# A change to a kernel

A Trainium2 kernel in Tile. Each change is traced through the code before it is run; then its result is given, and at the end why.

## The inputs

From the reference program:

~~~python
kernel_name = 'mk_decoder_postln_d4_seqx_r8_b645d0'
~~~

The reference program's inputs, by name, type and shape:

~~~text
x: float32 [4, 512, 128]
ctx_1024: float32 [4, 154, 128]
mask_BxSxS2_ik1: int32 [4, 512, 154]
mask_Bx1xSxS2_bk1: bool [4, 1, 512, 154]
L0_attn_Wq: float32 [128, 128]
L0_attn_bq: float32 [128]
L0_attn_Wk: float32 [128, 128]
L0_attn_bk: float32 [128]
L0_attn_Wv: float32 [128, 128]
L0_attn_bv: float32 [128]
L0_attn_Wo: float32 [128, 128]
L0_attn_bo: float32 [128]
L0_xattn_Wq: float32 [128, 128]
L0_xattn_bq: float32 [128]
L0_xattn_Wk: float32 [128, 128]
L0_xattn_bk: float32 [128]
L0_xattn_Wv: float32 [128, 128]
L0_xattn_bv: float32 [128]
L0_xattn_gamma: float32 [128]
L0_xattn_beta: float32 [128]
L0_ffn_w1_w: float32 [512, 128]
L0_ffn_w1_s: float32 [512]
L0_ffn_w2_w: float32 [512, 128]
L0_ffn_w2_s: float32 [512]
L0_ffn_h1_w: float32 [512, 512]
L0_ffn_h1_s: float32 [512]
L0_ffn_h2_w: float32 [512, 512]
L0_ffn_h2_s: float32 [512]
L0_ffn_w3_w: float32 [128, 512]
L0_ffn_w3_s: float32 [128]
L1_attn_W_in: float32 [128, 512]
L1_attn_conv_w: float32 [256, 4]
L1_attn_conv_b: float32 [256]
L1_attn_W_x: float32 [256, 40]
L1_attn_W_dt: float32 [8, 256]
L1_attn_b_dt: float32 [256]
L1_attn_A_log: float32 [256, 16]
L1_attn_D: float32 [256]
L1_attn_W_out: float32 [256, 128]
L1_xattn_Wq: float32 [128, 128]
L1_xattn_bq: float32 [128]
L1_xattn_Wk: float32 [128, 128]
L1_xattn_bk: float32 [128]
L1_xattn_Wv: float32 [128, 128]
L1_xattn_bv: float32 [128]
L1_xattn_Wo: float32 [128, 128]
L1_xattn_bo: float32 [128]
L1_ffn_w_q: float32 [128, 512]
L1_ffn_w_k: float32 [128, 512]
L1_ffn_w_gate: float32 [128, 64]
L1_ffn_value_experts: float32 [8, 8, 128, 64]
L1_ffn_output_experts: float32 [8, 8, 64, 128]
L2_attn_w_q: float32 [128, 1024]
L2_attn_w_kv: float32 [128, 1024]
L2_attn_w_o: float32 [1024, 128]
L2_attn_k_weights: float32 [1, 16, 1, 64]
L2_xattn_Wq: float32 [128, 128]
L2_xattn_bq: float32 [128]
L2_xattn_Wk: float32 [128, 128]
L2_xattn_bk: float32 [128]
L2_xattn_Wv: float32 [128, 128]
L2_xattn_bv: float32 [128]
L2_xattn_Wo: float32 [128, 128]
L2_xattn_bo: float32 [128]
L2_ffn_dw_kernel: float32 [128, 1, 3]
L2_ffn_dw_bias: float32 [128]
L2_ffn_pw_w: float32 [128, 128]
L2_ffn_pw_b: float32 [128]
L2_ffn_router_w: float32 [8, 128]
L2_ffn_router_b: float32 [8]
L2_ffn_expert_w: float32 [8, 128, 128]
L2_ffn_expert_b: float32 [8, 128]
L2_ffn_out_w: float32 [128, 128]
L2_ffn_out_b: float32 [128]
L2_ffn_norm_w: float32 [128]
L2_ffn_ff_down_w: float32 [32, 128]
L2_ffn_ff_down_b: float32 [32]
L2_ffn_ff_up_w: float32 [128, 32]
L2_ffn_ff_up_b: float32 [128]
L3_attn_W_down: float32 [128, 128]
L3_attn_tokeys: float32 [16, 8, 8]
L3_attn_toqueries: float32 [16, 8, 8]
L3_attn_tovalues: float32 [16, 8, 8]
L3_attn_W_unify: float32 [128, 128]
L3_attn_b_unify: float32 [128]
L3_xattn_Wq: float32 [128, 128]
L3_xattn_Wk: float32 [128, 128]
L3_xattn_Wv: float32 [128, 128]
L3_xattn_Wo: float32 [128, 128]
L3_ffn_shared_gate: float32 [128, 352]
L3_ffn_shared_up: float32 [128, 352]
L3_ffn_shared_down: float32 [352, 128]
L3_ffn_routed_gate: float32 [7, 128, 352]
L3_ffn_routed_up: float32 [7, 128, 352]
L3_ffn_routed_down: float32 [7, 352, 128]
L3_ffn_Wr: float32 [128, 7]
L3_ffn_routing_bias: float32 [7]
~~~

## The kernel

This version passes the check below. Parts that the changes do not touch are left out, as marked.

~~~python
# ... lines 1 to 4 stand in the diff
from concourse import mybir
from concourse._compat import with_exitstack
from concourse.masks import make_causal_mask, make_identity
F32 = mybir.dt.float32
BF16 = mybir.dt.bfloat16
U8 = mybir.dt.uint8
I32 = mybir.dt.int32
AF = mybir.ActivationFunctionType
# ... lines 13 to 16 left out
P = 128
B, S, D = 4, 512, 128
NT = S // P
H, DK = 16, 8
KC = 154
KR = KC - P
# ... lines 23 to 95 left out
        for at in (0, 64, 96):
# ... lines 97 to 107 left out
        return dict(wq=p["w_q"], wk=p["w_k"], wg=p["w_gate"], ve=ve, oe=oe)
    if name in ("L1_ffn", "L2_attn"):
        return dict(wq=p["w_q"], wkv=p["w_kv"], kw=_cols(p["k_weights"]), wo=_fold(p["w_o"]))
# ... lines 111 to 132 left out
        return dict(wr=p["Wr"], rb=_rows(p["routing_bias"]), gate=gate, up=up, dn=dn)
# ... lines 134 to 141 left out
def decoder_kernel(ctx: ExitStack, tc: tile.TileContext, x, ctxT, mask1, mask3, packs, offsets, out, layers):
# ... lines 143 to 147 left out
    small = ctx.enter_context(tc.tile_pool(name="small", bufs=6))
# ... lines 149 to 158 left out
    for name, bufs in (("s", 2), ("y", 1), ("v", 1)):
# ... lines 160 to 166 left out
        at = next_of("s")
        return bank[at].tile([P, 2, 512], F32, tag=at, name=name)
    def psum_pair(name):
        at = next_of("p")
# ... lines 171 to 175 left out
        at = next_of("t")
        return bank[at].tile(list(shape), dtype, tag=at, name=name)
    def psum_a(name, dtype=F32):
        at = next_of("a")
        return bank[at].tile([P, 512], dtype, tag=at, name=name)
    def psum_v(name, at="v"):
        return bank[at].tile([P, 512], F32, tag=at, name=name)
    xres = xpool.tile([P, B * NT, D], F32, tag="x", name="x_in")
    def load_x(b):
        nc.sync.dma_start(xres[:, b * NT : (b + 1) * NT, :], x[b].rearrange("(t p) d -> p t d", p=P))
    weights = {}
    def load_weights(i):
        name = layers[i]
        n = packs[name].shape[1]
        large = name.endswith("ffn")
        w = wpool.tile([P, WMAX[large]], F32, tag=f"w{large}", name=f"w_{name}", bufs=1 if large else 2)
        for at in range(0, n, 2048):
# ... lines 193 to 198 stand in the diff
        load_x(b)
    ctx_sb = const.tile([P, B, KC], F32, name="ctx_sb")
    mk3 = const.tile([P, B * NT, KC], U8, name="mk3")
    mk1 = const.tile([P, B * NT, KC], U8, name="mk1")
    nc.sync.dma_start(ctx_sb, ctxT.rearrange("b d k -> d b k"))
    nc.sync.dma_start(mk3, mask3.rearrange("b o (t p) k -> p (b o t) k", p=P))
    def load_mask1(side):
        with tc.tile_pool(name="mask_raw", bufs=1, side=side) as mp:
            raw = mp.tile([P, B * NT, KC], I32, name="raw")
# ... lines 208 to 229 left out
    for i, (_, shift, _) in enumerate(LOG1P_T):
# ... lines 231 to 246 left out
        rs = small.tile([P, n], F32, tag=f"rs{tag}", name=f"rs{tag}")
# ... lines 248 to 267 left out
    READY, TAIL, PIECE = "ready", "tail", "piece"
# ... lines 269 to 271 left out
        def take(self, kind, bufs=2):
# ... lines 273 to 275 left out
        def leave(self, n=None):
            for _ in range(len(self.open) if n is None else n):
                self.open.pop().close()
# ... lines 279 to 285 left out
    def copy_of(dst, raw, scales, bias, j):
        if bias is None:
            nc.gpsimd.tensor_scalar(dst[:, j, :], raw, scales[:, j : j + 1], None, ALU.mult)
        else:
            nc.gpsimd.tensor_scalar(
                dst[:, j, :], raw, scales[:, j : j + 1], bias[:, j : j + 1], ALU.mult, ALU.add
            )
# ... lines 293 to 317 left out
    def out_pieces(b, o, w, keep, cur, new, last, split=False):
        oT = keep.tile([P, S], F32, tag="oT", name="oT", bufs=1)
        ys = keep.tile([P, NT, D], F32, tag="ys", name="ys", bufs=1)
        xb = []
        def turn_over():
            pt = psum_a("ptO")
            for t in range(NT):
                nc.tensor.transpose(pt[:, t * P : (t + 1) * P], o[:, t].rearrange("p h d -> p (h d)"), ident)
            nc.scalar.copy(oT, pt)
            if "bo" in w:
                xb.append(with_bias(b, w["bo"], keep, cur))
            else:
                xb.append(cur["x"][:, b * NT : (b + 1) * NT, :])
# ... lines 331 to 338 left out
    def finish_pieces(b, ys, new, last, split=False):
        xs = new["x"][:, b * NT : (b + 1) * NT, :]
        stats = []
        def norm():
            if split:
                applied(xs, ys, NT, *stats)
            else:
                normed(xs, ys, NT, "f")
            if last:
                nc.sync.dma_start(out[b].rearrange("(t p) d -> p t d", p=P), xs)
        def turn_over():
            if not last:
                transposed4(new["xT"][:, b, :], xs)
        return [lambda: stats.extend(ln_stats(ys, NT, "f")), norm, turn_over] if split else [norm, turn_over]
    class Agenda(dict):
        def add(self, step, pieces):
            for f in pieces:
                self.setdefault(step, []).append(f)
                step += 1
        def run(self, step):
            for f in self.pop(step, []):
                f()
        def rest(self):
            while self:
                for f in self.pop(min(self)):
# ... lines 364 to 387 stand in the diff
            src, pieces = source(b)
            m = made[b] = {
                "qT": pool.tile([P, 4, S], F32, tag="qT", name="qT"),
                "kT": pool.tile([P, 4, S], F32, tag="kT", name="kT"),
                "v": vbuf[b % 2],
                "o": keep.tile([P, NT, H, DK], F32, tag="o", name="o", bufs=1),
            }
            def values():
# ... lines 396 to 402 left out
                if "bv" in w:
                    bv = w["bv"].rearrange("p (h d) -> p h d", h=H)[:, None, :, :].to_broadcast([P, NT, H, DK])
# ... lines 405 to 407 left out
            def queries():
                m["q"] = projected(w["wq"], src, S, pool, "q_raw")
                copy_of(m["qT"], m["q"], q_scales, bqs, 0)
            def keys():
# ... lines 412 to 417 stand in the diff
            at = [(t - 12, pieces[:-1]), (t - 10, pieces[-1:]), (t - 8, [queries, keys]), (t - 2, [values])]
            return at + [(t - 8 + 4 * j, [lambda j=j: copies(j)]) for j in range(1, 4)]
        def first(a, gp):
            n, qt = divmod(a, NT)
            b, j = divmod(n, 4)
            m, nm = made[b], nmbuf[j]
            sc = psum2("sc")
            for r in range(2):
                at = 32 * (2 * gp + r)
                nc.tensor.matmul(
                    sc[:, r, :], lhsT=m["qT"][at : at + ALL_ROWS, j, qt * P : (qt + 1) * P],
                    rhs=m["kT"][at : at + ALL_ROWS, j, :], start=True, stop=True,
                )
            return lambda: nc.vector.tensor_reduce(
                nm[:, qt, 2 * gp : 2 * gp + 2, _slot(j)], sc, AX.X, ALU.max, negate=True
            )
        weights_of, work = {}, []
        def second(s, gp):
            n, kt = divmod(s, NT)
            b, j = divmod(n, 4)
            m = made[b]
            sts = []
            for r in range(2):
                at = 32 * (2 * gp + r)
                st = psum_a("st")
                nc.tensor.matmul(
                    st, lhsT=m["kT"][at : at + ALL_ROWS, j, kt * P : (kt + 1) * P],
                    rhs=m["qT"][at : at + ALL_ROWS, j, :], start=True, stop=True,
                )
                sts.append(st)
            def exps():
                for r, st in enumerate(sts):
                    pT = work[0].tile([P, S], F32, tag="pT", name="pT", bufs=12)
                    nc.scalar.activation(pT, st, AF.Exp)
                    weights_of[s, 2 * gp + r] = pT
            return exps
# ... lines 454 to 480 left out
        def step(s):
            a, v = s + LEAD, s - LAG
            for h in range(2):
                red = first(a, h) if a < steps else None
                exps = second(s, 1 - h) if 0 <= s < steps else None
                if red:
                    red()
                if exps:
                    exps()
                if 0 <= v < steps:
                    sums(v, h)
                if h == 0:
                    if a >= NT and a % NT == 0 and a <= steps:
                        n = a // NT - 1
# ... lines 495 to 500 stand in the diff
                f()
                yield PIECE
        for s in range(-LEAD, 0):
            step(s)
            yield PIECE
            for f in agenda.pop(s, []):
                f()
                yield PIECE
        yield READY
        work.append(room.take("work"))
        for s in range(steps + LAG):
            if s % 16 == 4 and s // 16 + 1 < B:
                for at, fs in prepare(s // 16 + 1):
# ... lines 514 to 519 stand in the diff
        room.leave()
    def l0_attn(w, cur, new, last, room):
        keep, pool = room.take("keep"), room.take("early")
        cos = w["cos"].rearrange("p (t d) -> p t d", t=NT)
        sin = w["sin"].rearrange("p (t d) -> p t d", t=NT)
        half = D // 2
        def source(b):
            xs = cur["x"][:, b * NT : (b + 1) * NT, :]
            x1, x2 = xs[:, :, :half], xs[:, :, half:]
            rx = pool.tile([P, NT, D], F32, tag="rx", name="rx", bufs=1)
            rxT = pool.tile([P, S], F32, tag="rxT", name="rxT", bufs=1)
            def turned():
                tmp = pool.tile([P, 2, NT, half], F32, tag="tmp", name="tmp", bufs=1)
# ... lines 533 to 540 left out
    def l3_attn(w, cur, new, last, room):
        keep, pool = room.take("keep"), room.take("early")
# ... lines 543 to 549 left out
        yield from self_attention(w, source, DK ** -0.25, DK ** -0.25, room, keep, pool, cur, new, last)
    def cross_attention(w, cur, new, last, room, scale, mask=None, shuffled=False):
# ... lines 552 to 566 stand in the diff
        def masks(b):
            bt = slice(b * NT, (b + 1) * NT)
# ... lines 569 to 576 stand in the diff
            def turn_over(dst, of):
                pt = psum_a("ptm", BF16)
# ... lines 579 to 586 stand in the diff
            src = cur["xT"][:, b, :]
            cb = ctx_sb[:, b, :]
            m = made[b] = {
                "qT": pool.tile([P, 4, S], F32, tag="qT", name="qT"),
                "kT": pool.tile([P, 4, KC], F32, tag="kT", name="kT"),
                "kl": kls[b % 2], "v": vbuf[b % 2], "v2": v2s[b % 2],
            }
            if shuffled:
                m["zt"] = keep.tile([P, NT, D], F32, tag="zt", name="zt")
            else:
                m["o"] = keep.tile([P, NT, H, DK], F32, tag="o", name="o")
            def heads(j):
                if j == 0:
# ... lines 600 to 610 stand in the diff
                for g in range(4):
                    nc.tensor.matmul(
                        pv[32 * g : 32 * g + KR, P : 2 * P], lhsT=cb[:, P:KC], rhs=w["wv"], start=True, stop=True,
# ... lines 614 to 620 left out
                for g in range(4):
                    rows = slice(32 * g, 32 * g + KR)
                    of = pv[rows, P : 2 * P].rearrange("p (j g d) -> p j g d", g=4, d=DK)[:, :, g, :]
                    to = m["v2"][rows, :, g, :DK]
# ... lines 625 to 653 left out
                        nc.tensor.matmul(st, lhsT=identb, rhs=mn["mT"], start=True, stop=False, skip_group_check=True)
# ... lines 655 to 700 left out
        def more_sums(n):
# ... lines 702 to 722 left out
            if j == 3:
                zt = m["zt"]
                xs = cur["x"][:, b * NT : (b + 1) * NT, :]
                ys = keep.tile([P, NT, D], F32, tag="ys", name="ys")
                stats = []
# ... lines 728 to 736 left out
        def step(n):
            a = n + 2 if n + 2 < units else None
            now = n if 0 <= n < units else None
            half(a, now, 0)
            if 0 <= n - 1 < units:
                sums(n - 1)
            if 0 <= n + 1 < units:
                link_maxima(nmbuf[(n + 1) % 4], made[(n + 1) // 4]["qT"], (n + 1) % 4)
            yield PIECE
            for f in agenda.pop(n, []):
                f()
                yield PIECE
            half(a, now, 1)
            if 0 <= n - 1 < units:
                more_sums(n - 1)
            if now is not None:
                left(n)
            yield PIECE
# ... lines 755 to 761 stand in the diff
        work.append(room.take("work"))
# ... lines 763 to 770 stand in the diff
        room.leave()
    def l0_xattn(w, cur, new, last, room):
        return cross_attention(w, cur, new, last, room, 1.0, shuffled=True)
    def l1_xattn(w, cur, new, last, room):
        return cross_attention(w, cur, new, last, room, DK ** -0.5, mask=mk1)
    def l2_xattn(w, cur, new, last, room):
        return cross_attention(w, cur, new, last, room, DK ** -0.5)
    def l3_xattn(w, cur, new, last, room):
        return cross_attention(w, cur, new, last, room, DK ** -0.5, mask=mk3)
# ... lines 780 to 788 left out
    class Causal:
# ... lines 790 to 831 left out
            def norm():
                nc.vector.reciprocal(zs[:, :nt], zs[:, :nt])
                for i, (qt, at) in enumerate(self.PARTS[part]):
                    n = (qt + 1) * P
                    nc.gpsimd.tensor_tensor(
                        pr[:, :, at : at + n], pr[:, :, at : at + n], zs[:, i, :, None].to_broadcast([P, 2, n]), ALU.mult
                    )
            return maxima, exps, norm
        def turned(self, u, part):
            pt = psum2("ptc")
            for p in range(3):
                for kt, at in self.KEYS[part]:
                    for r in range(2):
                        for qt, of in sorted(self.PARTS[p]):
                            if qt >= kt:
                                to, lo = at + (qt - kt) * P, of + kt * P
# ... lines 848 to 863 left out
    def l1_ffn(w, cur, new, last, room):
        NH, NE, DH, NC = 8, 8, 64, 4
        units = B * NC
        keep, pool = room.take("keep"), room.take("early")
        causal = Causal(pool, room)
        made, gates, yTs, oTs, gTs, waiting = {}, {}, {}, {}, {}, []
        agenda = Agenda()
        state_x, state_T = cur["x"], cur["xT"]
        oe = w["oe"].rearrange("p (c e d) -> p c e d", c=NC, e=NE)
        row16 = pool.tile([P, 2 * NE], F32, name="row16", bufs=1)
        nc.vector.tensor_reduce(row16, ident.rearrange("p (i j) -> p j i", j=2 * NE), AX.X, ALU.max)
        pick = keep.tile([P, NE, 2, DH], BF16, name="pick", bufs=1)
        nc.vector.tensor_copy(
            pick, row16.rearrange("p (r e) -> p e r", r=2)[:, :, :, None].to_broadcast([P, NE, 2, DH])
# ... lines 878 to 886 stand in the diff
            gm = pool.tile([P, NT * NH, NE], F32, tag="gm", name="gm")
# ... lines 888 to 893 stand in the diff
                    nc.tensor.matmul(
# ... lines 895 to 900 left out
            def split():
                rest = gm.rearrange("p (t c r) e -> p t c (r e)", t=NT, c=NC)
                left = pool.tile([P, NT, NC, 2 * NE], F32, tag="left", name="left", bufs=1)
                for i in range(3):
                    part = pb[:, :, :, i, :]
                    nc.gpsimd.tensor_copy(part, rest)
                    if i < 2:
                        nc.gpsimd.tensor_tensor(left, rest, part, ALU.subtract)
                        rest = left
            def turn_over():
                pt = psum_t("ptG", (P, NC // 2, S), BF16)
                for cp in range(NC // 2):
                    for t in range(NT):
                        nc.tensor.transpose(
                            pt[:, cp, t * P : (t + 1) * P],
                            pb[:, t, 2 * cp : 2 * cp + 2].rearrange("p c i j -> p (c i j)"), identb,
                        )
                nc.vector.tensor_copy(gT, pt)
# ... lines 919 to 931 left out
        def values(u, t):
# ... lines 933 to 941 left out
            tmp = pool.tile([P, 2, NE, DH], F32, tag="vtmp", name="vtmp")
            nc.vector.tensor_tensor(
# ... lines 944 to 952 stand in the diff
            b, c = divmod(u, NC)
            rows = slice(64 * (c % 2), 64 * (c % 2) + 64)
            ps = psum2("psg")
            for i in range(2):
                nc.tensor.matmul(
                    ps[:, i, :], lhsT=pick[rows, 2 * ee + i].rearrange("p r k -> p (r k)"),
                    rhs=gates[b][1][rows, c // 2, :], start=True, stop=True,
                )
            gT = keep.tile([P, 2, S], F32, tag="gT", name="gT", bufs=4)
            nc.vector.tensor_tensor(gT, ps, oTs[u][:, None, :].to_broadcast([P, 2, S]), ALU.mult)
            gTs[u, ee] = gT
            waiting.append((u, ee))
        def project_next():
            if waiting and (len(waiting) > 1 or waiting[0] == (units - 1, 3)):
                project(*waiting.pop(0))
# ... lines 968 to 983 left out
            ys = keep.tile([P, NT, D], F32, tag="ys", name="ys", bufs=1)
            def turn_over():
                pt = psum_t("ptY")
                for t in range(NT):
                    nc.tensor.transpose(pt[:, t * P : (t + 1) * P], yT[:, t * P : (t + 1) * P], ident)
                nc.vector.tensor_tensor(
                    ys, pt.rearrange("p (t d) -> p t d", t=NT), state_x[:, b * NT : (b + 1) * NT, :], ALU.add
                )
# ... lines 992 to 1062 left out
        first, then, last_of = gate(0)
# ... lines 1064 to 1073 left out
        yield from step(-1)
        yield READY
        agenda.add(0, gate(1))
        for i in range(units):
# ... lines 1078 to 1085 stand in the diff
        yield from step(units)
        project_next()
        yield PIECE
        yield from agenda.rest()
        room.leave()
    def l2_attn(w, cur, new, last, room):
        NC = 8
        units = B * NC
        keep, pool = room.take("keep"), room.take("early")
        kw1 = pool.tile([P, NC], F32, name="kw1", bufs=1)
# ... lines 1096 to 1099 left out
        agenda = Agenda()
# ... lines 1101 to 1135 left out
                ys = keep.tile([P, NT, D], F32, tag="ys", name="ys", bufs=1)
# ... lines 1137 to 1190 left out
        values(0)
        yield PIECE
# ... lines 1193 to 1200 stand in the diff
        yield TAIL
        project(units - 1)
# ... lines 1203 to 1208 stand in the diff
        def gates(b, c):
            src = xT[:, b, :]
            if c == 0:
                ins[b] = pool.tile([P, 4, S], F32, tag="ha", name="ha")
            ps = psum_pair("ps12")
            for r, wt in enumerate((w["w1"], w["w2"])):
                nc.tensor.matmul(ps[r], lhsT=wt[:, c * P : (c + 1) * P], rhs=src, start=True, stop=True)
            sg = pool.tile([P, S], F32, tag="sg", name="sg")
# ... lines 1217 to 1223 stand in the diff
            ps = pairs[tag] = psum_pair("psh") if rs[0] == 0 else pairs[tag]
            for r in rs:
                o = 2 * oo + r
                for c in range(4):
# ... lines 1228 to 1234 stand in the diff
            return [lambda oo=oo: hidden(b, hids, outs, "h2", "h2s", "hc", oo) for oo in range(2)]
        def output(b):
            w3 = w["w3"].rearrange("p (c o) -> p c o", c=4)
            yp, hc = psum_a("yp3"), outs.pop(b)
            for t in range(NT):
                for c in range(4):
                    nc.tensor.matmul(
# ... lines 1242 to 1248 stand in the diff
            nc.gpsimd.tensor_tensor(ys, ys, xs[:, b * NT : (b + 1) * NT, :], ALU.add)
            return finish_pieces(b, ys, new, last, split=True)
        for c in range(4):
            gates(0, c)
# ... lines 1253 to 1256 left out
        yield READY
        mask = load_mask1("right" if room.side == "left" else "left")
        next(mask)
        for c in range(4):
            gates(1, c)
        left = []
# ... lines 1263 to 1310 stand in the diff
                "x1T": pool.tile([P, S], F32, tag="x1T", name="x1T"),
                "x1": pool.tile([P, NT, D], F32, tag="x1", name="x1"),
                "o1": pool.tile([P, NT, NE], F32, tag="o1", name="o1"),
                "hp": keep.tile([P, NT, D], F32, tag="hp", name="hp"),
# ... lines 1315 to 1383 left out
        def summed(s):
            b, t = divmod(s, NT)
            m = made[b]
            yw, cT = m.pop(("yw", t)), psum_v("cT")
# ... lines 1388 to 1391 left out
        def mapped(s):
            b, t = divmod(s, NT)
            m = made[b]
            mo = psum_a("mo")
# ... lines 1396 to 1402 stand in the diff
            ms = small.tile([P, NT], F32, tag="ms", name="ms")
            hT = keep.tile([P, S], F32, tag="hT", name="hT")
            ge = keep.tile([HID, S], F32, tag="ge", name="ge")
            ys = keep.tile([P, NT, D], F32, tag="ys", name="ys")
            xb = with_bias(b, w["upb"], keep, cur)
            def squares():
                for t in range(NT):
                    sq = keep.tile([P, D], F32, tag="sq", name="sq")
                    nc.scalar.activation(sq, hp[:, t, :], AF.Square, accum_out=ms[:, t : t + 1])
                nc.gpsimd.tensor_scalar(ms, ms, 1.0 / D, 1.0e-6, ALU.mult, ALU.add)
                nc.gpsimd.tensor_tensor(ms, ms, mhalf, ALU.pow)
            def scaled():
                for t in range(NT):
                    nc.vector.scalar_tensor_tensor(
                        hn[:, t, :], hp[:, t, :], ms[:, t : t + 1], w["nw"], ALU.mult, ALU.mult
                    )
                nc.gpsimd.tensor_tensor(xb, xb, hn, ALU.add)
            def turned():
                transposed4(hT, hn)
            def down():
                pd = psum_a("pd")
                nc.tensor.matmul(pd[:HID, :], lhsT=w["dn"], rhs=hT, start=True, stop=True)
                nc.scalar.activation(ge, pd[:HID, :], AF.Gelu, bias=w["dnb"][:HID, :])
            def up():
                pu = psum_a("pu")
                for t in range(NT):
                    nc.tensor.matmul(
                        pu[:, t * P : (t + 1) * P], lhsT=ge[:, t * P : (t + 1) * P], rhs=w["up"][:HID, :],
                        start=True, stop=True,
                    )
                nc.vector.tensor_tensor(ys, pu.rearrange("p (t d) -> p t d", t=NT), xb, ALU.add)
            stats, norm, over = finish_pieces(b, ys, new, last, split=True)
            return [squares, scaled, turned, down, lambda: (up(), stats()), norm, over]
# ... lines 1436 to 1438 left out
        yield READY
        for s in range(steps + 2):
            if s % NT == 0 and s // NT + 1 < B:
# ... lines 1442 to 1444 left out
            if 0 <= s - 1 < steps:
                summed(s - 1)
# ... lines 1447 to 1452 stand in the diff
        room.leave()
    def l3_ffn(w, cur, new, last, room):
        NE, HID, NCH = 8, 352, 3
        keep = room.take("keep")
        dn = w["dn"].rearrange("p (e c d) -> p e c d", e=NE, c=NCH)
        xs, xT = cur["x"], cur["xT"]
        weight, hidden, ys_of = {}, {}, {}
        agenda = Agenda()
        def routed(b):
# ... lines 1462 to 1467 left out
            pb = keep.tile([P, NT, 7], F32, tag="pb", name="pb")
# ... lines 1469 to 1474 left out
        def chosen(b):
            pb = weight[b]
# ... lines 1477 to 1502 left out
        def down(b, e):
# ... lines 1504 to 1513 left out
                ys = ys_of[b] = keep.tile([P, NT, D], F32, tag="ys", name="ys")
# ... lines 1515 to 1518 left out
            ys = ys_of[b]
# ... lines 1520 to 1545 left out
        yield READY
        for b in range(1, B):
# ... lines 1548 to 1553 stand in the diff
        room.leave()
    def l1_attn(w, cur, new, last, room):
        NS, R, NQ = 16, 8, 2
        steps = NS // NQ
        keep, one = room.take("keep", 1), room.take("early", 1)
        wx = w["wx"].rearrange("p (c n) -> p c n", c=2)
# ... lines 1560 to 1567 stand in the diff
            taps, w["w_in"][:, None, : 2 * P].to_broadcast([P, 4, 2 * P]),
            w["cwr"].rearrange("p (k d) -> p k d", k=4), ALU.mult,
# ... lines 1570 to 1573 left out
        pick = one.tile([P, 32], BF16, name="pick")
        nc.vector.tensor_copy(pick, row32)
# ... lines 1576 to 1578 left out
        def prepare(b):
# ... lines 1580 to 1595 left out
            def gates(c):
                ps = psum_a("psz")
                nc.tensor.matmul(ps, lhsT=w["w_in"][:, (2 + c) * P : (3 + c) * P], rhs=src, start=True, stop=True)
                nc.scalar.activation(m["sz"][:, c, :], ps, AF.Silu)
            def selected():
# ... lines 1601 to 1604 left out
                rest = m["dt"] = one.tile([P, S], F32, tag="rest", name="rest")
# ... lines 1606 to 1611 left out
            def exponentials(c):
# ... lines 1613 to 1620 left out
                nc.scalar.activation(pd, ab[:, c, :], AF.Exp, scale=-1.0)
                nc.scalar.activation(ab[:, c, :], ab[:, c, :], AF.Exp, scale=-1.0)
# ... lines 1623 to 1628 stand in the diff
                    nc.vector.scalar_tensor_tensor(e, sq[:, i, :], number, e, ALU.add, ALU.mult)
                for number, to in zip(LOG1P, (e, ln[:, c, :]), strict=True):
                    nc.vector.scalar_tensor_tensor(to, e, number, ab[:, c, :], ALU.add, ALU.mult)
            def ends():
                nc.gpsimd.tensor_tensor(m["de"], m["de"], ln, ALU.add)
                nc.gpsimd.tensor_tensor(m["du"], m["de"], m["xc"], ALU.mult)
            return (
                [
                    lambda: convolved(0), lambda: convolved(1), selected, lambda: exponentials(0),
                    lambda: exponentials(1), lambda: (gates(0), gates(1)),
# ... lines 1639 to 1642 left out
        def spread(g, kind, c):
            b, j = divmod(g, steps)
            m = made[b]
            if kind == "B":
                pb = psum2("pb")
# ... lines 1648 to 1691 left out
        def outputs(b):
# ... lines 1693 to 1699 left out
            ys = keep.tile([P, NT, D], F32, tag="ys", name="ys")
# ... lines 1701 to 1710 left out
            def summed_up():
                nc.vector.tensor_tensor(
                    ys, yps[0].rearrange("p (t d) -> p t d", t=NT), state_x[:, b * NT : (b + 1) * NT, :], ALU.add
                )
                stats()
            stats, norm, turn_over = finish_pieces(b, ys, new, last, split=True)
# ... lines 1717 to 1732 stand in the diff
            da = work[0].tile([P, 2, NQ, S], F32, name=f"da{i}", bufs=1)
            nc.gpsimd.memset(da[:, :, :, 0:1], 0.0)
            das.append(da)
        total = B * steps
        decays(0)
        for c in range(2):
            spread(0, "B", c)
            spread(0, "C", c)
        for g in range(total + 1):
            b, j = divmod(g, steps)
            if j == 1 and b + 1 < B:
                first, second, third = prepare(b + 1)
# ... lines 1745 to 1752 left out
            for c in range(2):
# ... lines 1754 to 1757 left out
                if g + 1 < total:
                    spread(g + 1, "B", c)
                    spread(g + 1, "C", c)
            if j == 0 and b >= 1:
                late.run(g)
                pieces = outputs(b - 1)
                if b < B:
                    early.add(g + 7, pieces[:1])
# ... lines 1766 to 1771 stand in the diff
        for f in pieces:
            f()
            yield PIECE
        room.leave()
    run = dict(
        L0_attn=l0_attn, L0_xattn=l0_xattn, L0_ffn=l0_ffn, L1_attn=l1_attn, L1_xattn=l1_xattn, L1_ffn=l1_ffn,
        L2_attn=l2_attn, L2_xattn=l2_xattn, L2_ffn=l2_ffn, L3_attn=l3_attn, L3_xattn=l3_xattn, L3_ffn=l3_ffn,
    )
    SINGLE = ("a0", "a1")
    ATTENTION = [
        dict(s=("s",), t=SINGLE, a=SINGLE), dict(s=("s",), t=SINGLE + ("y",), a=SINGLE + ("y",)),
        dict(t=SINGLE, a=SINGLE),
    ]
    FORWARD = [
        dict(p=("s",), t=SINGLE, a=SINGLE), dict(p=("s", "s", "yv"), t=SINGLE, a=SINGLE), dict(p=("s",), t=SINGLE, a=SINGLE),
    ]
    STATES = [dict(a=("y", "v")), dict(s=("s",), a=("a1",), t=("a1",)), dict(a=("y",), t=("y",))]
    THREE = dict(s=("s", "s", "s3"), t=("s", "s", "s3"))
    RINGS = dict(
# ... lines 1791 to 1812 stand in the diff
    if layers[0] != "L0_attn":
        cur["xT"] = xpool.tile([P, B, S], F32, tag="xT", name="xT_in")
        ring["t"] = SINGLE
        for b in range(B):
            transposed4(cur["xT"][:, b, :], cur["x"][:, b * NT : (b + 1) * NT, :])
    if "L0_ffn" not in layers:
        for _ in load_mask1("left"):
            pass
# ... lines 1821 to 1849 stand in the diff
    from concourse.bass_utils import run_bass_kernel_spmd
# ... lines 1851 to 1857 left out
    for name in LAYERS:
        p = {k[len(name) + 1 :]: np.asarray(v) for k, v in inputs.items() if k.startswith(name + "_")}
        parts = _layer_params(name, p)
        at, offsets[name] = 0, {}
# ... lines 1862 to 1877 left out
~~~

## The check

Each version is built for the chip and then run in the instruction-level simulator with its race detector on. The run must end, and the outputs must be finite and agree with the reference within bounds. A version can fail by a data race, a semaphore race, a deadlock, NaN or inf, wrong values, a read of memory that it has not written, or a refusal by the build. The simulator fills memory that was never written with NaN and refuses most reads of bytes that still belong to an earlier tile. Tile gives a tile its slot at its first write; tiles of one tag take their slots in the order in which the code first writes them, while other ready work may be reordered; a deadlock over slots is found when the kernel is built.

## Change 1, to the kernel above

~~~diff
--- before.py
+++ after.py
@@ -1,4 +1,5 @@
 from contextlib import ExitStack
+from itertools import chain, cycle
 import numpy as np
 import concourse.bass as bass
 import concourse.tile as tile
@@ -193,6 +194,7 @@
             to = min(n, at + 2048)
             nc.sync.dma_start(w[:, at:to], packs[name][:, at:to])
         weights[name] = {k: w[:, a : a + m] for k, (a, m) in offsets[name].items()}
+        weights[name]["spare"] = w[:, n:]
     load_x(0)
     load_weights(0)
     for b in range(1, B):
@@ -364,24 +366,22 @@
                     f()
                     yield PIECE
     def head_buffers(pool, tiles):
-        nmbuf, vbuf = [], []
-        for i in range(4):
-            t = pool.tile([P, NT, 4, 32], F32, name=f"nmbuf{i}", bufs=1)
-            nc.gpsimd.memset(t, 0.0)
-            nmbuf.append(t)
+        nmbuf, vbuf = [pool.tile([P, NT, 4, 32], F32, name=f"nmbuf{i}", bufs=1) for i in range(4)], []
         for i in range(2):
             vbuf.append(pool.tile([P, tiles, H, 32], F32, name=f"vbuf{i}", bufs=1))
+        def clear(j):
+            nc.gpsimd.memset(nmbuf[j], 0.0)
         def fill(i):
             nc.gpsimd.memset(vbuf[i], 0.0)
             nc.gpsimd.memset(vbuf[i][:, :, :, DK : DK + 1], 1.0)
-        return nmbuf, vbuf, fill
+        return nmbuf, vbuf, clear, fill
     def self_attention(w, source, q_scale, k_scale, room, keep, pool, cur, new, last):
         LEAD, LAG = 5, 2
         bqs = scaled(w["bq"], q_scale, pool, "bqs") if "bq" in w else None
         q_scales = scaled(member, q_scale, pool, "q_scales")
         k_scales = scaled(member, k_scale, pool, "k_scales")
-        nmbuf, vbuf, fill = head_buffers(pool, NT)
-        fill(0)
+        nmbuf, vbuf, clear, fill = head_buffers(pool, NT)
+        clear(0)
         made = {}
         agenda = Agenda()
         def prepare(b):
@@ -412,6 +412,8 @@
                 m["k"] = projected(w["wk"], src, S, pool, "k_raw")
                 copy_of(m["kT"], m["k"], k_scales, w["bk"], 0)
             def copies(j):
+                if b == 0:
+                    clear(j)
                 copy_of(m["qT"], m["q"], q_scales, bqs, j)
                 copy_of(m["kT"], m["k"], k_scales, w["bk"], j)
             t = 16 * b
@@ -495,6 +497,7 @@
                         link_maxima(nmbuf[n % 4], made[n // 4]["qT"], n % 4)
         for at, fs in prepare(0):
             agenda.add(at, fs)
+        agenda.add(-LEAD, [lambda: fill(0)])
         agenda.add(0, [lambda: fill(1)])
         for s in range(-12, -LEAD):
             for f in agenda.pop(s, []):
@@ -514,6 +517,7 @@
                     agenda.add(at, fs)
             step(s)
             agenda.run(s)
+            yield PIECE
         room.leave(2)
         yield TAIL
         yield from agenda.rest()
@@ -552,15 +556,14 @@
         keep, pool = room.take("keep"), room.take("early")
         bqs = scaled(w["bq"], scale, pool, "bqs") if "bq" in w else None
         q_scales = scaled(member, scale, pool, "q_scales")
-        nmbuf, vbuf, fill_values = head_buffers(pool, 1)
+        nmbuf, vbuf, clear, fill_values = head_buffers(pool, 1)
         kls = [pool.tile([P, 4, 4, 32], F32, name=f"kl{i}", bufs=1) for i in range(2)]
         v2s = [pool.tile([P, 4, 4, 32], F32, name=f"v2{i}", bufs=1) for i in range(2)]
         def fill(i):
-            nc.gpsimd.memset(kls[i], 0.0)
             fill_values(i)
             nc.gpsimd.memset(v2s[i], 0.0)
             nc.gpsimd.tensor_copy(v2s[i][:, :, :, DK], diagl[:, None, :].to_broadcast([P, 4, 4]))
-        fill(0)
+        clear(0)
         made = {}
         agenda = Agenda()
         units = 4 * B
@@ -569,8 +572,6 @@
             mq = pool.tile([P, NT, KC], BF16, tag="mq", name="mq")
             nc.vector.tensor_scalar(mq, mask[:, bt, :], 0.0, MASKED, ALU.not_equal, ALU.mult)
             ml = pool.tile([P, NT, 4, 32], BF16, tag="ml", name="ml")
-            nc.gpsimd.memset(ml, 0.0)
-            nc.gpsimd.tensor_copy(ml[:, :, :, :KR], mq[:, :, None, P:].to_broadcast([P, NT, 4, KR]))
             mT = pool.tile([P, S], BF16, tag="mT", name="mT")
             mlT = pool.tile([P, S], BF16, tag="mlT", name="mlT")
             made[b].update(mq=mq, mT=mT, mlT=mlT)
@@ -579,8 +580,11 @@
                 for t in range(NT):
                     nc.tensor.transpose(pt[:, t * P : (t + 1) * P], of(t), identb)
                 evacuate(dst, pt)
+            def leftover():
+                nc.gpsimd.memset(ml, 0.0)
+                nc.gpsimd.tensor_copy(ml[:, :, :, :KR], mq[:, :, None, P:].to_broadcast([P, NT, 4, KR]))
             return [
-                lambda: turn_over(mT, lambda t: mq[:, t, :P]),
+                lambda: (turn_over(mT, lambda t: mq[:, t, :P]), leftover()),
                 lambda: turn_over(mlT, lambda t: ml[:, t].rearrange("p g k -> p (g k)")),
             ]
         def prepare(b):
@@ -600,11 +604,17 @@
                     m["k"] = projected(w["wk"], cb, KC, pool, "k_raw")
                     m["q"] = projected(w["wq"], src, S, pool, "q_raw")
                 copy_of(m["kT"], m["k"], member, w["bk"], j)
+                copy_of(m["qT"], m["q"], q_scales, bqs, j)
+                if b < 2 and j == 0:
+                    nc.gpsimd.memset(m["kl"], 0.0)
+                if b == 0 and j > 0:
+                    clear(j)
+                if b < 2 and j == 1:
+                    fill(b)
                 nc.gpsimd.tensor_tensor(
                     m["kl"][:, j, :, :KR], m["kT"][:, j, None, P:].to_broadcast([P, 4, KR]),
                     diag[:, :, None].to_broadcast([P, 4, KR]), ALU.mult,
                 )
-                copy_of(m["qT"], m["q"], q_scales, bqs, j)
             def values():
                 pv = psum_a("pvx")
                 nc.tensor.matmul(pv[:, :P], lhsT=cb[:, :P], rhs=w["wv"], start=True, stop=True)
@@ -755,7 +765,6 @@
         agenda.add(-3, prepare(0))
         agenda.run(-3)
         yield PIECE
-        agenda.add(0, [lambda: fill(1)])
         for n in range(-2, 0):
             yield from step(n)
         yield READY
@@ -763,8 +772,9 @@
         for n in range(units + 1):
             if n % 4 == 1 and n // 4 + 1 < B:
                 agenda.add(n, prepare(n // 4 + 1))
-            for _ in step(n):
-                pass
+            yield from step(n)
+            if n >= units - 3 and cur["aside"]:
+                cur["aside"].pop(0)()
         room.leave(2)
         yield TAIL
         yield from agenda.rest()
@@ -878,9 +888,7 @@
         )
         parts = []
         for i in range(2):
-            t = pool.tile([P, NT, NC, 4, 2 * NE], BF16, name=f"parts{i}", bufs=1)
-            nc.gpsimd.memset(t, 0.0)
-            parts.append(t)
+            parts.append(pool.tile([P, NT, NC, 4, 2 * NE], BF16, name=f"parts{i}", bufs=1))
         def gate(b):
             src = state_T[:, b, :]
             sig = pool.tile([P, NT * NH, NE], F32, tag="sig", name="sig", bufs=1)
@@ -888,6 +896,8 @@
             gT = keep.tile([P, NC // 2, S], BF16, tag="gateT", name="gateT")
             gates[b] = gm.rearrange("p (t h) e -> p t h e", t=NT), gT
             pb = parts[b % 2]
+            if b < 2:
+                nc.gpsimd.memset(pb, 0.0)
             def logits():
                 pg = psum_t("pg")
                 for t in range(NT):
@@ -944,9 +954,10 @@
                 tmp, ps.rearrange("p r (e k) -> p r e k", e=NE),
                 gates[b][0][:, t, 2 * c : 2 * c + 2, :, None].to_broadcast([P, 2, NE, DH]), ALU.mult,
             )
-            nc.gpsimd.tensor_tensor(tmp[:, :, :4], tmp[:, :, :4], tmp[:, :, 4:], ALU.add)
-            nc.gpsimd.tensor_tensor(tmp[:, :, :2], tmp[:, :, :2], tmp[:, :, 2:4], ALU.add)
-            nc.gpsimd.tensor_tensor(
+            of = nc.gpsimd if u else nc.vector
+            of.tensor_tensor(tmp[:, :, :4], tmp[:, :, :4], tmp[:, :, 4:], ALU.add)
+            of.tensor_tensor(tmp[:, :, :2], tmp[:, :, :2], tmp[:, :, 2:4], ALU.add)
+            of.tensor_tensor(
                 made[u][2][:, t, :].rearrange("p (r k) -> p r k", r=2), tmp[:, :, 0], tmp[:, :, 1], ALU.add
             )
         def gated(u, ee):
@@ -1078,8 +1089,7 @@
             p = i + 2
             if p % NC == 1 and p // NC + 1 < B:
                 agenda.add(i, gate(p // NC + 1))
-            for _ in step(i):
-                pass
+            yield from step(i)
             agenda.run(i)
         room.leave(2)
         yield TAIL
@@ -1193,8 +1203,7 @@
         yield from step(-1)
         yield READY
         for i in range(units):
-            for _ in step(i):
-                pass
+            yield from step(i)
             agenda.run(i)
         ended(units - 1)
         room.leave(2)
@@ -1203,6 +1212,22 @@
         yield PIECE
         yield from agenda.rest()
         room.leave()
+    EB, LEFT, PICK = (0, 512), (512, 1024), (1536, 64)
+    def split_bias(w):
+        eb, pick = (w["spare"][:, a : a + n].bitcast(BF16) for a, n in (EB, PICK))
+        rest = w["spare"][:, LEFT[0] : sum(LEFT)]
+        def first():
+            nc.gpsimd.memset(pick, 0.0)
+            for at in (0, 64, 96):
+                nc.gpsimd.memset(pick[at : at + 1, :], 1.0)
+            nc.gpsimd.tensor_copy(eb, w["eb"])
+        def second():
+            nc.gpsimd.tensor_tensor(rest[64:, :], w["eb"][64:, :], eb[64:, :], ALU.subtract)
+            nc.gpsimd.tensor_copy(eb[64:, :], rest[64:, :])
+        def third():
+            nc.gpsimd.tensor_tensor(rest[96:, :], rest[96:, :], eb[96:, :], ALU.subtract)
+            nc.gpsimd.tensor_copy(eb[96:, :], rest[96:, :])
+        return [first, second, third]
     def l0_ffn(w, cur, new, last, room):
         keep, pool = room.take("keep"), room.take("early")
         ins, hids, outs, xs, xT = {}, {}, {}, cur["x"], cur["xT"]
@@ -1217,7 +1242,7 @@
             nc.scalar.activation(sg, ps[0], AF.Silu, scale=w["s1"][:, c : c + 1])
             nc.vector.scalar_tensor_tensor(ins[b][:, c, :], ps[1], w["s2"][:, c : c + 1], sg, ALU.mult, ALU.mult)
         pairs = {}
-        def hidden(b, of, to, wt, ws, tag, oo, rs=(0, 1)):
+        def hidden(b, of, to, wt, ws, tag, oo, rs=(0, 1), later=None):
             if oo == 0 and rs[0] == 0:
                 to[b] = keep.tile([P, 4, S], F32, tag=tag, name=tag)
             wv = w[wt].rearrange("p (c o) -> p c o", c=4)
@@ -1228,7 +1253,12 @@
                     nc.tensor.matmul(
                         ps[r], lhsT=wv[:, c, o * P : (o + 1) * P], rhs=of[b][:, c, :], start=(c == 0), stop=(c == 3),
                     )
-                nc.scalar.activation(to[b][:, o, :], ps[r], AF.Gelu, scale=w[ws][:, o : o + 1])
+                def activated(o=o, of=ps[r]):
+                    nc.scalar.activation(to[b][:, o, :], of, AF.Gelu, scale=w[ws][:, o : o + 1])
+                if later is None:
+                    activated()
+                else:
+                    later.append(activated)
         def layer1(b):
             return [lambda oo=oo: hidden(b, ins, hids, "h1", "h1s", "hb", oo) for oo in range(2)]
         def layer2(b):
@@ -1242,7 +1272,7 @@
                         yp[:, t * P : (t + 1) * P], lhsT=hc[:, c, t * P : (t + 1) * P], rhs=w3[:, c, :],
                         start=(c == 0), stop=(c == 3),
                     )
-            ys = keep.tile([P, NT, D], F32, tag="ys", name="ys")
+            ys = new["x"][:, b * NT :, :] if b == B - 1 else keep.tile([P, NT, D], F32, tag="ys", name="ys")
             nc.vector.tensor_tensor(
                 ys, yp.rearrange("p (t d) -> p t d", t=NT), w["s3"][:, None, :].to_broadcast([P, NT, D]), ALU.mult
             )
@@ -1263,48 +1293,47 @@
         for b in range(B - 1):
             for f in layer2(b) + left + layer1(b + 1):
                 f()
+            if b == B - 2:
+                break
             stats, norm, turn_over = output(b)
             stats()
-            if b + 2 < B:
-                for c in range(4):
-                    gates(b + 2, c)
+            for c in range(4):
+                gates(b + 2, c)
             norm()
             left = [turn_over]
             if b == 0:
                 list(mask)
         room.leave(1)
         yield TAIL
+        stats, norm, turn_over = output(B - 2)
+        yield PIECE
+        stats()
+        yield PIECE
+        norm()
+        yield PIECE
+        later = []
         for oo in range(2):
             for r in range(2):
-                hidden(B - 1, hids, outs, "h2", "h2s", "hc", oo, (r,))
+                hidden(B - 1, hids, outs, "h2", "h2s", "hc", oo, (r,), later)
                 yield PIECE
-        for f in left:
+                if (oo, r) == (0, 1):
+                    turn_over()
+                    yield PIECE
+        for f in later:
             f()
-            yield PIECE
+        yield PIECE
         stats, norm, turn_over = output(B - 1)
+        room.leave()
         yield PIECE
         for f in (stats, norm, turn_over):
             f()
             yield PIECE
-        room.leave()
     def l2_ffn(w, cur, new, last, room):
         NE, HID = 8, 32
         steps = B * NT
         keep, pool = room.take("keep"), room.take("early")
         made, agenda, state_T = {}, Agenda(), cur["xT"]
-        eb = pool.tile([P, NE * D], BF16, name="ebp", bufs=1)
-        rest = pool.tile([P, NE * D], F32, name="ebrest", bufs=1)
-        pick = pool.tile([P, P], BF16, name="pick", bufs=1)
-        nc.gpsimd.memset(pick, 0.0)
-        for at in (0, 64, 96):
-            nc.gpsimd.memset(pick[at : at + 1, :], 1.0)
-        nc.gpsimd.tensor_copy(eb, w["eb"])
-        yield PIECE
-        nc.gpsimd.tensor_tensor(rest[64:, :], w["eb"][64:, :], eb[64:, :], ALU.subtract)
-        nc.gpsimd.tensor_copy(eb[64:, :], rest[64:, :])
-        yield PIECE
-        nc.gpsimd.tensor_tensor(rest[96:, :], rest[96:, :], eb[96:, :], ALU.subtract)
-        nc.gpsimd.tensor_copy(eb[96:, :], rest[96:, :])
+        eb, pick = (w["spare"][:, a : a + n].bitcast(BF16) for a, n in (EB, PICK))
         def prepare(b):
             src = state_T[:, b, :]
             m = made[b] = {
@@ -1396,7 +1425,7 @@
             nc.tensor.matmul(mo[:, :D], lhsT=m.pop(("cs", t)), rhs=w["ow"], start=True, stop=True)
             nc.vector.tensor_tensor(m["hp"][:, t, :], mo[:, :D], m["x1"][:, t, :], ALU.add)
             if t == NT - 1:
-                agenda.add(s + 3, ends(b))
+                agenda.add(s + (3 if b < B - 1 else 1), ends(b))
         def ends(b):
             hp = made.pop(b)["hp"]
             hn = keep.tile([P, NT, D], F32, tag="hn", name="hn")
@@ -1447,6 +1476,7 @@
             if 0 <= s - 2 < steps:
                 mapped(s - 2)
             agenda.run(s)
+            yield PIECE
         room.leave(1)
         yield TAIL
         yield from agenda.rest()
@@ -1548,6 +1578,7 @@
             agenda.add(b * NE * NCH - 8, [lambda b=b: routed(b), lambda b=b: chosen(b)])
         for q in range(6, steps + 1):
             chunk(q)
+            yield PIECE
         chunk(steps + 1)
         yield TAIL
         yield from agenda.rest()
@@ -1560,8 +1591,6 @@
         wout = w["wout"].rearrange("p (c d) -> p c d", c=2)
         state_x, state_T = cur["x"], cur["xT"]
         na = one.tile([P, 2 * NS], F32, name="na")
-        nc.scalar.activation(na, w["alog"], AF.Exp)
-        nc.vector.tensor_scalar(na, na, -1.0, None, ALU.mult)
         nav = na.rearrange("p (c n) -> p c n", c=2)
         taps = one.tile([P, 4, 2 * P], F32, name="taps")
         nc.gpsimd.tensor_tensor(
@@ -1623,6 +1652,9 @@
                 sq = squares[c] = one.tile([P, len(LOG1P_T), S], F32, tag="sq", name="sq")
                 for i, (scale, _, _) in enumerate(LOG1P_T):
                     nc.scalar.activation(sq[:, i, :], pd, AF.Square, scale=scale, bias=shifts[:, i : i + 1])
+                if b == 0 and c == 0:
+                    nc.scalar.activation(na, w["alog"], AF.Exp)
+                    nc.vector.tensor_scalar(na, na, -1.0, None, ALU.mult)
             def logarithm(c):
                 e, sq = es.pop(c), squares.pop(c)
                 for i, (_, _, number) in enumerate(LOG1P_T):
@@ -1717,16 +1749,15 @@
             return projected, summed_up, norm, turn_over
         first, second, third = prepare(0)
         yield PIECE
-        for i, f in enumerate(first[:5]):
-            f()
-            yield PIECE
-            if i >= 3:
+        for i in (0, 1, 5, 2, 3, 4):
+            first[i]()
+            yield PIECE
+            if i in (3, 4):
                 second[i - 3]()
-                yield PIECE
+                if i == 3:
+                    yield PIECE
         third()
-        for f in first[5:]:
-            f()
-            yield PIECE
+        yield PIECE
         yield READY
         work.append(room.take("work"))
         for i in range(2):
@@ -1766,6 +1797,7 @@
                     late.add(g + 7, pieces[1:2])
                     late.add(g + 8, [lambda end=pieces[2:]: [f() for f in end]])
             late.run(g)
+            yield PIECE
         assert not early and not late
         room.leave(2)
         yield TAIL
@@ -1791,22 +1823,22 @@
         L0_ffn=FORWARD, L3_ffn=FORWARD, L1_attn=STATES,
         L1_ffn=[dict(s=("s",), t=("s",)), THREE, THREE], L2_attn=[THREE, THREE, dict(t=SINGLE)],
     )
-    LEADS = dict(L1_attn=4)
+    ORDER = dict(
+        L0_xattn="BABBABBABABABAA", L1_attn="BABBABBAABABBAAABBAABBABAA", L1_xattn="BABBABBABBBBA",
+        L1_ffn="BAABBABBABBABBABBA", L2_attn="ABBABBABBAABABABABA", L2_xattn="BABBABBABBBBA",
+        L2_ffn="BAABABABBBABABA", L3_attn="BAABABABABABABABABABAB", L3_xattn="BABBABBABABABBA", L3_ffn="AABBABBABABBABBBA",
+    )
+    BESIDE = ("L0_xattn", "L1_attn", "L1_xattn", "L2_attn", "L2_xattn", "L2_ffn", "L3_xattn", "L3_ffn")
     class Layer:
         def __init__(self, i, cur):
-            name = layers[i]
+            name = self.name0 = layers[i]
             self.new, self.rings = {}, RINGS.get(name, ATTENTION)
             side = "left" if i % 2 == 0 else "right"
             self.gen = run[name](weights[name], cur, self.new, i == len(layers) - 1, Room(f"l{i}", side))
-        def go(self, phase, until=None):
+        def go(self, phase):
             ring.clear()
             ring.update(self.rings[phase])
-            for got in self.gen:
-                if got == until or got == READY:
-                    return False
-                if until is None:
-                    return True
-            return False
+            r = next(self.gen, TAIL); print(self.name0, phase, r); return r == PIECE
     THIRD = ("L1_ffn", "L2_attn")
     banks(SINGLE)
     cur = {"x": xres, "xT": None}
@@ -1821,29 +1853,39 @@
     if layers[0] in THIRD:
         banks(("s3",))
     layer = Layer(0, cur)
-    layer.go(0, READY)
+    while layer.go(0):
+        pass
     for i, name in enumerate(layers):
         last = i == len(layers) - 1
+        cur["aside"] = []
         if not last:
             load_weights(i + 1)
+            if layers[i + 1] == "L2_ffn":
+                cur["aside"] += split_bias(weights[layers[i + 1]])
         layer.new["x"] = xpool.tile([P, B * NT, D], F32, tag="x", name=f"x{i}")
         if not last:
             layer.new["xT"] = xpool.tile([P, B, S], F32, tag="xT", name=f"xT{i}")
         if name in THIRD:
             banks(("s3",))
-        layer.go(1, TAIL)
+        while layer.go(1):
+            pass
+        for f in cur["aside"]:
+            f()
         if not last and layers[i + 1] not in THIRD:
             banks(SINGLE)
         after = None if last else Layer(i + 1, layer.new)
-        ended, begun = False, after is None
-        for _ in range(LEADS.get(after and layers[i + 1], 0)):
-            after.go(0)
-        while not (ended and begun):
-            if not ended:
-                ended = not layer.go(2)
-            for _ in range(2):
-                if not begun:
-                    begun = not after.go(0)
+        ended, begun = False, last
+        pattern = "" if last else ORDER.get(layers[i + 1], "")
+        for who in chain(pattern, cycle("ABB")):
+            if ended and begun:
+                break
+            if who == "A":
+                ended = ended or not layer.go(2)
+            elif not begun:
+                begun = not after.go(0)
+            elif not ended and not last and layers[i + 1] in BESIDE:
+                after.go(1)
+        cur = layer.new
         layer = after
 def kernel(**inputs):
     import concourse.bacc as bacc
~~~

### Trace

1. Hunks in order.
- Import of `chain` and `cycle`.
- `weights[name]["spare"] = w[:, n:]`, a view of the weight tile's tail.
- `head_buffers`: the `nmbuf` memsets become `clear(j)`.
- Self attention: `clear(0)` at once, `clear(j)` in `copies(j)`, `fill(0)` at agenda step -5, one PIECE per step.
- Cross attention: `clear`, the `kl` memset and `fill` move into `heads(j)`; `ml` is filled in the first mask piece; steps yield; `aside` pieces run at the end.
- L1_ffn: `parts` memset inside `gate(b)`, and the u = 0 adds on VectorE. L1_ffn and L2_attn yield per step.
- `split_bias` writes eb, rest and pick in `spare`.
- L0_ffn: output(2) moves to the tail, activations are deferred, the last `ys` lies in `new["x"]`, and the pools leave earlier.
- L2_ffn and L3_ffn: yields, and in L2_ffn an earlier end.
- L1_attn: `na` is written later, the prologue is reordered, and yields are added.
- Driver: `ORDER`, `BESIDE`, one piece per `go`, and a print.

2. Spare widths. EB = (0, 512) float32 words, bitcast to 1024 BF16 = NE * D. `rest = w["spare"][:, LEFT[0] : sum(LEFT)]` is 512:1536, so 1024 float32. PICK is 1536:1600, so 128 BF16. The three do not overlap. 1600 words must be free behind L2_ffn's weights. The `WMAX` line is left out. The printed L3_ffn views alone imply `dn` 3072 columns and, with HID 352, gate and up of about 2816 each if packed plainly, so the large tile is probably near 8700. The largest layer may get an empty slice; whether the builder minds is not shown.

3. Who writes eb and pick before L2_ffn reads them? `cur["aside"] += split_bias(...)` happens in the L2_xattn iteration, after `load_weights(i + 1)`. `cur` follows `cur = layer.new`, the same dict that was given to `Layer(i + 1, layer.new)`, so the generator sees it. units = 16; `if n >= units - 3` holds for n = 13, 14, 15, 16, which is four chances for three pieces, and a leftover loop follows. L2_ffn's phase 0 starts after that. `pick` is memset whole, `eb` is copied whole, and `rest` is written on 64: before it is read on 64: and 96:. Start partitions 0, 64 and 96 are those of the earlier code. GpSimd touches only SBUF. Closed by `for f in cur["aside"]: f()`.

4. Self attention clears. `first(a, gp)` for unit j of batch 0 starts at a = 4j, so s = 4j - 5: -1, 3, 7. `copies(j)` is at -8 + 4j: -4, 0, 4. Each clear comes before its first maximum. `clear(0)` is issued during setup. `fill(0)` is popped at s = -5 and `values` at -2. `fill(1)` at 0 is before `values(1)` at 14. No NaN column and no overwritten value arises.

5. Cross attention clears. `agenda.add(-3, prepare(0))` puts one entry per step. Unit a is begun at n = a - 2, so `heads(1)` must be at -2 or earlier, `heads(2)` at -1 or earlier, and `heads(3)` at 0 or earlier. `clear(j)` in `heads(j)` therefore precedes its maxima. `nc.gpsimd.memset(m["kl"], 0.0)` at j = 0 precedes the `kl` write below it.

6. Could `fill(b)` at j = 1 wipe values already written? That depends on where `values` stands in the list which `prepare` returns. Those lines are left out. `sums(0)` comes at n = 1, before that step's agenda entry, so `values` must be at step 0 or earlier, hence joined to some head. After heads(1), heads(2) or heads(3) it is sound; with heads(0) it would be wiped. This stays open. The mask change is ordered: `leftover()` stands in entry one and the `ml` transposes in entry two.

7. L0_ffn trips. b = 0: output(0), gates(2). b = 1: output(1), gates(3). b = 2: layer2(2), the turn_over of batch 1, layer1(3), break. In the tail output(2) pops outs[2], so each batch is output once. `room.leave(1)` closes "early" after gates(3) was consumed by layer1(3). `activated(o=o, of=ps[r])` binds its own values. `later` runs before output(3) pops outs[3].

8. Do deferred activations block the "s" bank? The two pairs fill both slots of "s". The tail pieces are output, stats, norm, two hiddens, turn_over, two hiddens (8), activations (9), output (10), then three more. L1_attn phase 0 has 1 + 6 + 1 + 1 = 9 PIECEs, and READY at B10. STATES[0] names only "y" and "v". In "BABBABBAABABBAAABBAABBABAA" eight A's precede B10 and two follow before B11. Activations and `room.leave()` are thus issued before L1_attn's first phase 1 piece takes "work" and "s". No circular wait.

9. Last `ys` in `new["x"]`: b = 3 gives columns 12:, the same as `xs`. It is written by VectorE and GpSimd before `applied(xs, ys)`, in place with identical patterns. `new["x"]` exists by phase 2. Stats are taken before the overwrite. The body of `applied` is left out; Tile orders the accesses.

10. L1_attn order (0, 1, 5, 2, 3, 4): convolutions, gates, selected, exponentials(0), logarithm piece 0, exponentials(1), piece 1, third. "sq" has one buffer and is consumed by logarithm(0) before exponentials(1) rewrites it. `na` is written at b = 0, c = 0 and is first needed by `decays(0)` after READY.

11. L1_ffn: `gate(b)` memsets `parts[b % 2]` for b = 0 and 1 before `split` runs. u = 0 adds on VectorE use the same SBUF slices with exact overlap; both inputs start at partition 0. Closed.

12. `after.go(1)` beside a tail. Does it need `new["x"]` before it exists? L1_attn calls `outputs` only at g = 8, and it gets about three pieces. L2_ffn calls `ends(0)` eagerly at s = 5, its sixth phase 1 piece. Its pattern has eight B's in all, and phase 0 takes several. Attention finish pieces come later. L3_ffn finishes batch 0 after 24 chunks. Exact piece counts are left out in places, but the margins look intended. L2_attn's phase 1 needs "s3", which is opened because L1_ffn is in THIRD and stays open because L2_attn is in THIRD too; L1_ffn itself is not in BESIDE.

13. Reads of the last batch: L2_ffn prepares batch 3 at s = 8, later than the pieces counted. The others look one batch ahead from 0. The added overlap of "work" with the previous "keep" costs space on opposite sides; no total can be formed.

14. Driver end: for the last layer begun is true, B does nothing, and A runs to exhaustion, where `next(self.gen, TAIL)` ends it. The print changes no instruction.

15. Weighing: no fault follows from the printed lines. The open points are `fill(b)` against `values`, the pool space with overlapping layers, and an empty `spare`. The riskiest new access is L2_ffn's eb and pick in the weight tile's tail, closed by the `aside` loop before `Layer(i + 1, ...)`. The forecast is a pass, with moderate doubt from the unseen lines.

Verdict before the run: it passes the check (chance of passing: 66 in 100).

### Result

The version read memory that it had not written, or went out of bounds.

~~~text
RuntimeError: Attempt to read data for sbuf tensor ms_16209 (id: 2346) accessed memory that's uninitialized
~~~

## Trying a fix

The message says that tile `ms` of L2_ffn was read before it was written. `ends(b)` lists `squares`, which writes `ms`, before `scaled`, which reads it. The loop calls `mapped(s - 2)` and then `agenda.run(s)`, which pops only the key `s`. For batch 3, `mapped(15)` runs at loop step 17. The change's `else 1` therefore files `squares` under 16, already past, and `scaled` under 17. `agenda.run(17)` issues `scaled` at once, while `squares` waits for `agenda.rest()`. With the old 3 both keys, 18 and 19, lay ahead. A repair must file the first piece no earlier than loop step 17, so the offset from `mapped`'s argument is at least 2. The value 2 keeps the earlier end. The other changed agenda entry, `agenda.add(-LEAD, ...)`, is filed before its step is popped.

~~~diff
--- before.py
+++ after.py
@@ -1426,5 +1426,5 @@
             nc.vector.tensor_tensor(m["hp"][:, t, :], mo[:, :D], m["x1"][:, t, :], ALU.add)
             if t == NT - 1:
-                agenda.add(s + (3 if b < B - 1 else 1), ends(b))
+                agenda.add(s + (3 if b < B - 1 else 2), ends(b))
         def ends(b):
             hp = made.pop(b)["hp"]
~~~

Batch 3 now gets keys 17 to 23: `agenda.run(17)` issues `squares`, and `rest()` issues `scaled` from key 18 on. Batch 2 stays one or more pieces ahead, from key 14. The tail still holds nine pieces, so the interleaving with L3_attn keeps its length. The remaining risk is a fault that this one hid, in the L3 layers or in `fill(b)` against `values`; no space or slot count grows. Chance of passing: 84 in 100.

The patched version passed the check.

The run bears out the cause: with the offset at 2 the check passes (the patched version was not run on a chip). The patch cures the fault; `squares` runs at loop step 17 and the rest follow in key order. The keys of batch 3 lie one step later than the change asked for; the tail holds nine pieces either way. The try is too strict in saying that a repair must file the first piece no earlier than step 17. Putting `yield from agenda.rest()` in place of `agenda.run(s)` on the last trip pops the smallest key first, so it would issue `squares` before `scaled` too. It would, however, move every tail piece to before `yield TAIL`, so the filing line is the better place to mend.

## Why change 1 failed

The deciding rule comes from the code: `run(step)` pops the exact step alone, and a key already passed is left for `rest`, behind those later keys of the same list that the loop still pops. Before the change the offset of 3 outran the lag of two in `mapped(s - 2)`, so every batch's first key lay ahead of the loop.

A chip would be harmed too (not run): by the code, `hn` would be formed from whatever bytes lay in the slot of `ms`.

The trace in hindsight. No step visited the line. Step 1 reduces it to "an earlier end", and step 12 follows only `ends(0)` at s = 5, where the unchanged offset of 3 applies. Step 13 looks at batch 3 only for its preparation.

It was assumed that a smaller offset merely starts the last pieces sooner. The printed `range(steps + 2)`, `mapped(s - 2)`, `agenda.run(s)` and `self.pop(step, [])` are enough to work the last trip by hand, and the list `[squares, scaled, turned, down, ...]` then names the read.

Step 15 is therefore false where it says that no fault follows from the printed lines. The counts in step 8 (nine PIECEs, eight A's before the tenth B) hold on recount.

To carry over. When an edit changes the step at which agenda pieces are filed, compute the first key against the step the loop is in when it files them, on every trip that files, and see what becomes of a key that has already passed.
